# A change to a kernel

A Trainium2 kernel in raw Bass. Each change is traced through the code before it is run; then its result is given, and at the end why.

## The inputs

The reference program's inputs, by name, type and shape:

~~~text
x: float32 [3125, 128]
src: int32 [103125]
dst: int32 [103125]
edge_attr_64: float32 [103125, 64]
L0_gnn_W1: float32 [128, 128]
L0_gnn_b1: float32 [128]
L0_gnn_W2: float32 [128, 128]
L0_gnn_b2: float32 [128]
L1_gnn_W_in: float32 [128, 128]
L1_gnn_b_in: float32 [128]
L1_gnn_W_out: float32 [128, 128]
L1_gnn_b_out: float32 [128]
L1_gnn_w_ih: float32 [384, 256]
L1_gnn_w_hh: float32 [384, 128]
L1_gnn_b_ih: float32 [384]
L1_gnn_b_hh: float32 [384]
L2_gnn_u: float32 [64, 64]
L2_gnn_w1: float32 [256, 256]
L2_gnn_b1: float32 [256]
L2_gnn_w2: float32 [256, 256]
L2_gnn_b2: float32 [256]
L2_gnn_w3: float32 [256, 128]
L2_gnn_b3: float32 [128]
L3_gnn_Ws0: float32 [128, 256]
L3_gnn_Wn0: float32 [128, 256]
L3_gnn_b0: float32 [256]
L3_gnn_Ws1: float32 [256, 128]
L3_gnn_Wn1: float32 [256, 128]
L3_gnn_b1: float32 [128]
~~~

## The kernel

This version passes the check below. Parts that the changes do not touch are left out, as marked.

~~~python
from contextlib import ExitStack
import concourse.bass as bass
from concourse import mybir
F32 = mybir.dt.float32
F32R = mybir.dt.float32r
BF16 = mybir.dt.bfloat16
FP16 = mybir.dt.float16
U8 = mybir.dt.uint8
I32 = mybir.dt.int32
ALU = mybir.AluOpType
ACT = mybir.ActivationFunctionType
AX = mybir.AxisListType
N = 3125
E = 103125
D = 128
DE = 64
LO, HI = 125, 25
# ... lines 18 to 25 left out
QL = 126
# ... lines 27 to 42 left out
CH = 392
NC = 8
NP = CH * NC
# ... lines 46 to 57 left out
FLAG_FROM = 13
# ... lines 59 to 63 left out
def gnn_program(nc, x, src, dst, edge_attr, p, out):
    with ExitStack() as ctx:
# ... lines 66 to 71 left out
        xT = sb("xT", [D, NP], F32)
        eaT = sb("eaT", [D, NP], F32)
        rowb = sb("rowb", [D, NP], F32)
        wa = sb("wa", [D, HI * D], F32)
        wb = sb("wb", [D, HI * D], F32)
# ... lines 77 to 87 left out
        mean_w = sb("mean_w", [D, 1], F32)
        cols = sb("cols", [D, 32], F32)
# ... lines 90 to 105 left out
        bank = [ctx.enter_context(nc.psum_tensor(f"bank{i}", [128, 512], F32)) for i in range(8)]
# ... lines 107 to 110 left out
        before = free[:, 0:GP * NS * 2].bitcast(BF16).rearrange("p (g b) -> p g b", g=GP)
# ... lines 112 to 160 left out
        one_bf = wb[:, 6 * TE * DE:6 * TE * DE + 1].bitcast(BF16)[:, 0:1]
        upper = [a[:, :].bitcast(BF16).rearrange("p (w h) -> p w h", h=2) for a in oh_dst_row]
        ea_in = [a[:, r * TE * DE:(r + 1) * TE * DE].rearrange("p (j f) -> p j f", j=TE)
                 for a, n in ((wb, 6), (rowb[:, 2 * nd:], RE - 6)) for r in range(n)]
        w_order = [f"wih{i}" for i in range(6)] + [f"whh{i}" for i in range(3)]
        wt = {n: wl1[:, (i + 3) * D:(i + 4) * D] for i, n in enumerate(w_order)}
        gate_w = wl1[:, 3 * D:9 * D]
        gate_pairs = gate_w.rearrange("p (g k n) -> p g k n", g=3, k=2)
        wt["L0_gnn_W1"], wt["L0_gnn_W2"] = wl3[:, 0:D], wl3[:, D:2 * D]
# ... lines 170 to 176 left out
        ws1 = wl3[:, 512:768].rearrange("p (k n) -> p k n", k=2)
        wn1 = wl3[:, 768:1024].rearrange("p (k n) -> p k n", k=2)
        def late(h, a, n):
            return counts_all[:, h, RAW_AT + 4 * a:RAW_AT + 4 * (a + n)].bitcast(F32)
        bias_w = late(22, 0, 2 * D).rearrange("p (k n) -> p k n", k=2)
        BIAS_AT, PARTS = 96, 3
        bias_rows = slice(BIAS_AT, BIAS_AT + 2 * PARTS)
        bias_f = eaT[bias_rows, 0:3 * D]
        bias_part = wb[bias_rows, 14 * D:17 * D].bitcast(BF16)[:, 0:3 * D]
        bias_bf = wl1[bias_rows, 0:3 * D].bitcast(BF16)[:, 0:3 * D]
        has_edges = eaT[bias_rows, :].bitcast(BF16)[:, 0:NP]
        edge_rows = eaT[bias_rows, :].bitcast(BF16)[:, NP:2 * NP]
        raw_ih = counts_all[:, 19:22, RAW_AT:RAW_AT + 8 * D].bitcast(F32)
        raw_hh = counts_all[:, 19:22, RAW_AT + 8 * D:RAW_AT + 12 * D].bitcast(F32)
        raw = [late(18, 0, D), late(18, D, D)] + [late(19 + w // 2, w % 2 * D, D) for w in range(6)] + [late(19 + g, 2 * D, D) for g in range(3)]
        C_B1, C_B2, C_BIH, C_BHH, C_L2B1, C_L2B2, C_L2B3, C_L3B0, C_L3B1, C_U, C_L2BU = \
            0, 1, 2, 5, 8, 10, 12, 13, 15, 16, 17
        C_BR, C_BZ, C_EPS = 19, 20, 21
        C_BN, C_BF, FOLD_AT = 28, 29, 400
        C_BIN, C_BOUT, C_MIN, C_MOUT, C_MID, C_LOW = 22, 23, 24, 25, 26, 27
# ... lines 197 to 202 left out
        g_bad = small[:, 6:7]
# ... lines 204 to 206 left out
        g_flag_lists = small[0:1, 4:5].bitcast(I32)
# ... lines 208 to 243 left out
        def chunk(c):
            return slice(c * CH, (c + 1) * CH) if isinstance(c, int) else bass.ds(c * CH, CH)
# ... lines 246 to 323 left out
        def wait_back_all(eng, i, k=NGR - 1):
            for b in {k, max(k - 1, 0)}:
                wait_back(eng, i, b)
# ... lines 327 to 352 left out
        def flag_of_odd(eng):
            eng.wait_ge(s["flag_odd"], 2)
            return eng.value_load(g_flag_odd, min_val=0, max_val=1)
# ... lines 356 to 358 left out
        def flag_of_lists(eng):
            eng.wait_ge(s["flag_lists"], 2)
            return eng.value_load(g_flag_lists, min_val=0, max_val=1)
        def general_sources(pool, k, taken, after):
            source, target = GENERAL[k]
            with pool.If(taken):
# ... lines 365 to 373 left out
                else:
# ... lines 375 to 381 left out
                    nc.gpsimd.nop().then_inc(g_sem(k, "table_made"), 1)
                pool.wait_ge(g_sem(k, "table_made"), 2 * turn(k) + 2)
                with pool.Fori(0, EPP) as j:
# ... lines 385 to 389 left out
                    elif source != "ones":
                        pool.dma_start(g_idx, source.rearrange("(p e) -> p e", p=LO)[:, bass.ds(j, 1)]).then_inc(g_loaded[k], 16)
                        pool.wait_ge(g_loaded[k], j * 32 + 32)
                        pool.nop().then_inc(s["g_idx_seen"], 1)
# ... lines 394 to 416 left out
        def general_products(pe, k, taken, after, again=None):
# ... lines 418 to 446 left out
        def _(sp):
# ... lines 448 to 461 left out
            for e in range(NE):
# ... lines 463 to 473 left out
                if e >= X_FROM and (e - X_FROM) % X_EVERY == 0 and (e - X_FROM) // X_EVERY <= PAIRS:
                    h = (e - X_FROM) // X_EVERY * 2
                    a, n = h * LO, min(2, HI - h)
                    sp.dma_start(wa[:LO, h * D:(h + n) * D], x[a:a + n * LO, :].rearrange("(p r) f -> p (r f)", r=n)).then_inc(s["x_in"], 16)
            deg_row = deg_d.rearrange("(a n) -> a n", a=1)
            sent = SENT * 2 * LO
            sp.wait_ge(s["ea_kept"], -(-sent // (EW * EB)))
            sp.dma_start(deg_row[:, 0:sent], eaT[DE:DE + 1, 0:sent]).then_inc(s["deg_out"], 16)
# ... lines 482 to 486 left out
            with sp.If(flag_of_lists(sp)):
                sp.wait_ge(s["a_kept"], 1)
                sp.dma_start(deg_d.rearrange("(a n) -> a n", a=1), eaT[DE:DE + 1, :]).then_inc(s["deg_again"], 16)
                sp.wait_ge(s["deg_again"], 16)
                degrees_to_tiles(s["deg_again"])
            sp.wait_ge(s["fold_kept"], 3)
            sp.wait_ge(s["bias_split"], 4)
            sp.dma_start(gate_w_d, gate_w).then_inc(s["ws_out"], 16)
            sp.dma_start(eaT[DE:2 * DE, :], eaT[0:DE, :]).then_inc(s["ea_twice"], 16)
# ... lines 496 to 501 left out
            sp.wait_ge(s["gates_done"], 4 * NC - 2)
            sp.dma_start(l2w2, p["L2_gnn_w2"].rearrange("(k p) n -> p k n", k=2)).then_inc(s["l2w_in"], 16)
            with sp.If(flag_of_odd(sp)):
                sp.wait_ge(s["gates_done"], 4 * NC)
                sp.dma_start(eaT[DE:2 * DE, :], eaT[0:DE, :]).then_inc(s["ea_twice"], 16)
# ... lines 507 to 516 left out
            with sp.If(flag_of(sp)):
                sp.wait_ge(s["g_redo"], R_NODES + 8)
                for k, (g, n) in enumerate(GROUPS):
                    sp.dma_start(rows_of_out(k), wb[:LO, g * D:(g + n) * D]).then_inc(s["out_again"], 16)
                sp.wait_ge(s["out_again"], 16 * NGR)
        @block.gpsimd
        def _(pool):
# ... lines 524 to 532 left out
            nc.gpsimd.memset(mean_w[:, :], 1.0 / D).then_inc(s["const_made"], 1)
            nc.gpsimd.memset(cols[:, C_EPS:C_EPS + 1], EPS).then_inc(s["const_made"], 1)
            nc.gpsimd.memset(g_bad, 0.0)
            nc.gpsimd.memset(ones_bf, 1.0).then_inc(s["const_made"], 1)
            nc.gpsimd.memset(eaT[:, N:NP], 0.0).then_inc(s["pad_made"], 1)
# ... lines 538 to 556 left out
            for q in range(NQ):
                pool.wait_ge(s["idx_made"], q + 1)
                for k, ids in enumerate((dst, src)):
                    nc.gpsimd.indirect_dma_start(lists_i[:, (2 * q + k) * SLOTS:(2 * q + k + 1) * SLOTS], None, ids.rearrange("(e a) -> e a", a=1),
                                                 bass.IndirectOffsetOnAxis(list_idx[:QL, q:q + 1], 0)).then_inc(list_in[q], 16)
# ... lines 562 to 581 left out
        def _(act):
            def col_load(c, ap, n):
                act.dma_start(cols[0:ap.shape[0] // n, c:c + n], ap.rearrange("(k p) -> p k", k=n)).then_inc(s["w_in"], 16)
# ... lines 585 to 600 left out
            act.dma_start(wt["L0_gnn_W1"], p["L0_gnn_W1"]).then_inc(s["w_in"], 16)
            act.dma_start(wt["L0_gnn_W2"], p["L0_gnn_W2"]).then_inc(s["w_in"], 16)
            act.wait_ge(s["const_made"], 7)
            nc.scalar.activation(small[:, 10:11], mean_w[:, :], ACT.Copy)
            def keep_lists(q):
# ... lines 606 to 608 left out
                nc.scalar.activation(lo_list[:, a:b, :], turned[0].rearrange("p j c -> p c j")[:, 0:QL, :], ACT.Copy).then_inc(s["list_kept"], 1)
# ... lines 610 to 628 left out
            def keep_edges(g):
                ne = len(edge_blocks(g))
                act.wait_ge(s["apart_made"], g + 1)
                nc.scalar.activation(eaT[0:DE + 1, EB * g * EW:(EB * g + ne) * EW], bank[5 + g % 2][0:DE + 1, FOLDED_AT:FOLDED_AT + ne * EW], ACT.Copy).then_inc(s["ea_kept"], 1)
            xn = wa[:LO, :].rearrange("p (h f) -> p h f", h=HI)
            def keep_x(i):
                g, n = GROUPS[i]
                act.wait_ge(s["xt_made"], i + 1)
                nc.scalar.activation(at_nodes(xT[:, g * LO:(g + n) * LO], n), by_node(bank[7][:, 0:n * LO], n), ACT.Copy).then_inc(s["xt_kept"], 1)
# ... lines 638 to 641 left out
            def keep_fold(i):
                if i < 3:
# ... lines 644 to 646 left out
                    if i == 2:
                        nc.scalar.activation(cols[:, C_BF:C_BF + 3], bank[7][:, FOLD_AT:FOLD_AT + 3], ACT.Copy).then_inc(s["fold_kept"], 1)
# ... lines 649 to 651 left out
                if i == 3:
                    nc.scalar.activation(bias_f, bank[7][bias_rows, 0:3 * D], ACT.Copy).then_inc(s["bias_kept"], 1)
                else:
                    g, n = ((0, 4), (4, 2))[i - 4]
                    nc.scalar.activation(wl1[:, (3 + g) * D:(3 + g + n) * D], bank[7][:, 0:n * D], ACT.Copy).then_inc(s["fold_kept"], 1)
# ... lines 657 to 695 left out
            def widen_set(q, pair, h, u):
# ... lines 697 to 699 left out
                nc.scalar.activation(set_buffer(u, m), counts[:, SETS[u][0]:sum(SETS[u]), chunk(c)], ACT.Copy).then_inc(s["set_a_ready"], 1)
# ... lines 701 to 712 left out
            def deviations(i, part):
                n = n_place(i, part)
                act.wait_ge(s["norm_var"], parts_until(i, part))
                nc.scalar.activation(n["sd"], n["var"], ACT.Sqrt, bias=cols[:LO, C_EPS:C_EPS + 1], scale=1.0 / D).then_inc(s["norm_sd"], 1)
# ... lines 717 to 727 left out
            def keep_back(i, k):
                g, n = GROUPS[k]
                act.wait_ge(s["norm_back"], NGR * i + k + 1)
                nc.scalar.activation(at_nodes(xT[:, g * LO:(g + n) * LO], n), by_node(bank[BACK_BANK[i][k]][:, 0:n * LO], n), ACT.Copy).then_inc(s["xt_a"], 1)
# ... lines 732 to 746 left out
            def hidden_state(c, done):
                nc.scalar.activation(wa[:, chunk(c)], wb[:, chunk(c)], ACT.Relu, bias=cols[:, C_B1:C_B1 + 1]).then_inc(s[done], 1)
            for c in range(1, NC):
                widen_set(0, c // 2, c % 2, 1)
                act.wait_ge(s["sum_kept"], c)
# ... lines 752 to 762 left out
            act.wait_ge(s["sum_kept"], NC)
# ... lines 764 to 778 left out
            with act.If(taken):
                act.wait_ge(s["g_redo"], R_TILES + 4)
                nc.scalar.activation(n_whole("sd")[:, 0:20], n_whole("var")[:, 0:20], ACT.Sqrt, bias=cols[:LO, C_EPS:C_EPS + 1], scale=1.0 / D).then_inc(s["g_redo"], 1)
# ... lines 782 to 802 left out
            for c in range(NC):
                act.wait_ge(s["gates_done"], 4 * c + 1)
                if c >= 2:
                    act.wait_ge(s["gate_y"], c - 1)
                nc.scalar.activation(gate_place(c, 0), bank[0][:, 0:CH], ACT.Sigmoid, bias=cols[:, C_BR:C_BR + 1]).then_inc(s["gate_r"], 1)
                act.wait_ge(s["gates_done"], 4 * c + 2)
                nc.scalar.activation(gate_place(c, 1), bank[1][:, 0:CH], ACT.Sigmoid, bias=cols[:, C_BZ:C_BZ + 1], scale=-1.0).then_inc(s["gate_z"], 1)
# ... lines 810 to 814 left out
                nc.scalar.activation(gate_place(c, 3), gate_place(c, 2), ACT.Tanh, bias=cols[:, C_BN:C_BN + 1]).then_inc(s["gate_n"], 1)
# ... lines 816 to 881 left out
            with act.If(taken):
                act.wait_ge(s["g_redo"], R_NODES + 4)
                nc.scalar.activation(n_whole("sd"), n_whole("var"), ACT.Sqrt, bias=cols[:LO, C_EPS:C_EPS + 1], scale=1.0 / D).then_inc(s["g_redo"], 1)
        @block.vector
        def _(dve):
# ... lines 887 to 890 left out
            nc.vector.tensor_scalar(last_dst, g_last, 0.5, 1.0 / BW, ALU.add, ALU.mult).then_inc(s["dve_w"], 1)
            dve.wait_ge(s["dve_w"], landed.next())
            def compare(q0, q1):
                for g in range(GP):
                    nc.vector.tensor_scalar(before[:, g, q0:q1], block_no[:, q0:q1], last_dst[:, g:g + 1], None, ALU.is_gt).then_inc(s["before_made"], 1)
            def list_starts(q):
                b, at_q = (0, 0) if q == 0 else (1, Q_AT[q] - QL)
                nc.vector.scalar_tensor_tensor(picked[:, q * QL:(q + 1) * QL], bank[b][:QL, at_q:at_q + QL], float(GE), ident[:QL, :QL],
                                               ALU.mult, ALU.mult, accum_out=first_edge[:, q:q + 1]).then_inc(s["dve_w"], 1)
                dve.wait_ge(s["dve_w"], landed.next())
                nc.vector.tensor_scalar(list_idx[:QL, q:q + 1], first_edge[:, q:q + 1], float(E - SLOTS), None, ALU.min).then_inc(s["idx_made"], 1)
            def edge_starts(b):
# ... lines 903 to 905 left out
                nc.vector.tensor_scalar(starts_f[:, e0:e1], bank[b][0:1, first:q1 - q0:BW], float(GE), float(E - ECAP), ALU.mult, ALU.min).then_inc(s["dve_w"], 1)
# ... lines 907 to 910 left out
            def make_lists(q):
# ... lines 912 to 914 left out
                nc.vector.tensor_scalar(half_i, l_src, -0.5, 0.5, ALU.add, ALU.mult).then_inc(s["dve_w"], 1)
                nc.vector.tensor_scalar(hi_i, l_src, 0.5 - LO, 0.5 / LO, ALU.add, ALU.mult).then_inc(s["dve_w"], 1)
                nc.vector.tensor_scalar(dst_25, l_dst, float(HI), key_base[:QL, q:q + 1], ALU.mult, ALU.add).then_inc(s["dve_w"], 1)
# ... lines 918 to 921 left out
                nc.vector.scalar_tensor_tensor(dst_25, hi_i, 2.0, dst_25, ALU.mult, ALU.add).then_inc(s["dve_w"], 1)
# ... lines 923 to 927 left out
                nc.vector.scalar_tensor_tensor(src_odd, half_i, -2.0, l_src, ALU.mult, ALU.add).then_inc(s["dve_w"], 1)
                nc.vector.scalar_tensor_tensor(list_bf[:, q % 2, 0, :], hi_i, -float(LO), half_i, ALU.mult, ALU.add).then_inc(s["list_made"], 1)
# ... lines 930 to 938 left out
            nc.vector.tensor_tensor(unsorted, dst_i, dst_next, ALU.is_gt).then_inc(s["dve_w"], 1)
            dve.wait_ge(s["dve_w"], landed.n + 1)
            nc.vector.tensor_reduce(g_bad[:LO, :], unsorted, AX.X, ALU.max).then_inc(s["dve_w"], 1)
# ... lines 942 to 951 left out
            nc.vector.scalar_tensor_tensor(spans[:, 1:NE + 1], ends_f[:, 1:NE + 1], float(GE), starts_f[:, 0:NE], ALU.mult, ALU.subtract).then_inc(s["dve_w"], 1)
# ... lines 953 to 958 left out
            nc.vector.scalar_tensor_tensor(g_bad[0:1, :], g_most[0:1, :], float(ECAP), g_bad[0:1, :], ALU.is_gt, ALU.max).then_inc(s["dve_w"], 1)
            landed.next()
            for g in range(NGP):
                r, n = g % 2, blocks_of(g)
                b0 = g * GB
                dve.wait_ge(s["list_kept"], 2 * min((b0 + n - 1) // QL, NQ - 1) + 2)
# ... lines 965 to 983 left out
                if g == NQ:
                    nc.vector.tensor_tensor(crowded[:QL, :], lists_i.rearrange("p (q s) -> p q s", q=NQ)[:, :, SLOTS - 1], past_block[:QL, :],
                                            ALU.is_lt).then_inc(s["dve_w"], 1)
                    dve.wait_ge(s["dve_w"], landed.next())
                    nc.vector.scalar_tensor_tensor(crowded[:QL, :], list_idx[:QL, :], float(E - SLOTS), crowded[:QL, :], ALU.is_ge, ALU.is_lt).then_inc(s["dve_w"], 1)
                    dve.wait_ge(s["dve_w"], landed.next())
                    nc.vector.tensor_tensor(past_two[:QL, :], lists_i.rearrange("p (q s) -> p q s", q=NQ)[:, :, D], past_two[:QL, :],
                                            ALU.is_lt).then_inc(s["dve_w"], 1)
                    dve.wait_ge(s["dve_w"], landed.next())
                    nc.vector.tensor_tensor(crowded[:QL, :], crowded[:QL, :], past_two[:QL, :], ALU.max).then_inc(s["dve_w"], 1)
                    dve.wait_ge(s["dve_w"], landed.next())
# ... lines 995 to 1003 stand in the diff
                if g >= 2:
                    dve.wait_ge(s["ea_made"], EB * (g - 1))
                r0 = es[0] % RD
                nc.vector.scalar_tensor_tensor(oh_dst[r][:, 0:ne * TE, :],
                                               dst_e[:, r0:r0 + ne, :].rearrange("p e (j a) -> p (e j) a", a=1).to_broadcast([128, ne * TE, EW]), -float(EB * g * EW),
# ... lines 1009 to 1014 left out
            nc.vector.memset(xT[:, N:NP], 0.0).then_inc(s["pads_made"], 1)
# ... lines 1016 to 1019 left out
            general_one_hots(dve, 0, bad_lists, lambda c: nc.vector.tensor_copy(eaT[0:DE + 1, chunk(c)], bank[c][0:DE + 1, 0:CH]))
# ... lines 1021 to 1028 left out
            nc.vector.tensor_scalar(g_most[:LO, :], g_most[:LO, :], 120.0, None, ALU.is_gt).then_inc(s["dve_w"], 1)
            landed.next()
            dve.wait_ge(s["dve_w"], landed.next())
            nc.vector.tensor_tensor(g_any[:QL, :], g_most[:QL, :], g_bad[:QL, :], ALU.max).then_inc(s["flag_part"], 1)
            dve.wait_ge(s["sqrt_made"], 1)
            nc.vector.tensor_tensor(dis_col[:, :], dis_col[:, :], dis_tmp[:, :], ALU.mult).then_inc(s["dve_w"], 1)
# ... lines 1035 to 1037 left out
            def scaled_nodes(*groups):
                for g, n in [GROUPS[k] for k in groups]:
                    nc.vector.tensor_tensor(xn[:, g:g + n, :], xn[:, g:g + n, :],
                                            dis_col[:, g:g + n].rearrange("p (h a) -> p h a", a=1).to_broadcast([LO, n, D]),
                                            ALU.mult).then_inc(s["nodes_made"], 1)
            def low_nodes(*groups):
                for i in groups:
                    g, n = GROUPS[i]
                    dve.wait_ge(s["f_hi_made"], i + 1)
                    nc.vector.tensor_tensor(f_lo[:, g:g + n, :], xn[:, g:g + n, :], f_hi[:, g:g + n, :].bitcast(F32),
                                            ALU.subtract).then_inc(s["f_lo_made"], 1)
            scaled_nodes(0)
            dve.wait_ge(s["flag_made"], 1)
            nc.vector.tensor_scalar(g_flag, bank[3][0:1, 0:1], 0.0, None, ALU.is_gt).then_inc(s["flag_made"], 1)
            scaled_nodes(1)
            def conv(q, pair, off, u):
                m = off * 3 + u // 2
                dve.wait_ge(s["set_d_used"], pair * 6 + (24 * q + m + 1))
                nc.vector.tensor_copy(set_buffer(u, m), counts[:, SETS[u][0]:sum(SETS[u]), chunk(pair * 2 + off)]).then_inc(s["set_d_ready"], 1)
# ... lines 1057 to 1061 left out
            nc.vector.tensor_tensor(dis_rest, dis_col[:, :], dis_part[:, 0, :], ALU.subtract).then_inc(s["dis_split"], 1)
# ... lines 1063 to 1065 left out
            nc.vector.tensor_tensor(dis_part[:, 2, :], dis_rest, dis_part[:, 1, :], ALU.subtract).then_inc(s["dis_split"], 1)
# ... lines 1067 to 1070 left out
            scaled_nodes(2, 3)
            low_nodes(2)
            conv(0, 0, 0, 2)
            low_nodes(3)
            scaled_nodes(4)
# ... lines 1076 to 1082 stand in the diff
                nc.vector.tensor_reduce(cols[:, C_MID:C_MID + 1], ident[:, BIAS_AT:BIAS_AT + 2 * PARTS].rearrange("p (k n) -> p k n", k=2)[:, :, 1:3], AX.XY, ALU.add)
# ... lines 1084 to 1095 stand in the diff
                    if squared:
                        nc.vector.tensor_tensor(rowb[:, chunk(c)], rowb[:, chunk(c)], rowb[:, chunk(c)], ALU.mult).then_inc(s["rowb_sq"], 1)
                        dve.wait_ge(s["rowb_sq"], c + 1)
                    dve.wait_ge(s["set_d_used"], pair * 6 + (24 * q + 3 * off + 3 + 2))
                    kept = dest(c) if callable(dest) else dest[:, chunk(c)]
                    nc.vector.tensor_tensor(kept, bank[off][:, 0:CH], rowb[:, chunk(c)], ALU.mult).then_inc(s["sum_kept"], 1)
                def body(pair, last):
                    for h in range(2):
                        if first_last or h or not isinstance(pair, int) or pair:
                            conv(q, pair, h, 4)
                        ahead = not (last and h == 1)
                        if ahead:
                            conv(q, pair, h + 1, 0)
                        elif then is not None:
                            conv(then, 0, 0, 0)
                        if early is not None:
                            early(pair * 2 + h)
                        keep(pair, h)
                        if ahead:
                            conv(q, pair, h + 1, 2)
                        if more is not None:
                            dve.wait_ge(s["sum_kept"], pair * 2 + (NC * q + h + 1))
# ... lines 1118 to 1125 left out
            def lower_halves(i, groups=range(NGR)):
                for k in groups:
                    g, n = GROUPS[k]
                    dve.wait_ge(s["f_hi_made"], i * NGR + k + 1)
                    nc.vector.tensor_tensor(f_lo[:, g:g + n, :], bank[4 + k % 4][:LO, 0:n * D].rearrange("p (h f) -> p h f", h=n),
                                            f_hi[:, g:g + n, :].bitcast(F32), ALU.subtract).then_inc(s["f_lo_made"], 1)
# ... lines 1132 to 1140 left out
            def variances(i, part):
# ... lines 1142 to 1148 left out
                nc.vector.tensor_tensor(n["gap"], n["gap"], n["gap"], ALU.mult).then_inc(s["dve_w"], 1)
                dve.wait_ge(s["dve_w"], landed.next())
                nc.vector.scalar_tensor_tensor(n["var"], n["gap"], D / 4.0, n["var"], ALU.mult, ALU.add).then_inc(s["norm_var"], 1)
            def scales(i, part):
# ... lines 1153 to 1156 left out
                nc.vector.scalar_tensor_tensor(n["shift"], n["sum"], -0.5, n["scale"], ALU.mult, ALU.mult).then_inc(s["norm_scale"], 1)
# ... lines 1158 to 1168 left out
            def keep_back(i, k):
                g, n = GROUPS[k]
                dve.wait_ge(s["norm_back"], NGR * i + k + 1)
                nc.vector.tensor_copy(at_nodes(xT[:, g * LO:(g + n) * LO], n), by_node(bank[BACK_BANK[i][k]][:, 0:n * LO], n)).then_inc(s["xt_d"], 1)
            def low_part(i, q, k):
                g, n = GROUPS[k]
                dve.wait_ge(s["f_hi_made"], q * NGR + k + 1)
                nc.vector.tensor_tensor(f_lo[:, g:g + n, :], z_group(i, k), f_hi[:, g:g + n, :].bitcast(F32), ALU.subtract).then_inc(s["f_lo_made"], 1)
# ... lines 1177 to 1203 left out
            def all_looked():
# ... lines 1205 to 1213 left out
                nc.vector.tensor_scalar(g_flag_odd, bank[2][0:1, 0:1], 0.0, None, ALU.is_gt).then_inc(s["flag_odd"], 1)
# ... lines 1215 to 1218 left out
            def state_times_factor(c, kept, done):
                dve.wait_ge(s[kept], c + 1)
                nc.vector.tensor_tensor(wa[:, chunk(c)], wa[:, chunk(c)], rowb[:, chunk(c)], ALU.mult).then_inc(s[done], 1)
            def states_again():
                nc.vector.tensor_copy(set_buffer(0, 0), counts[:, SETS[0][0]:sum(SETS[0]), chunk(0)])
                for c in range(NC - 1):
                    state_times_factor(c, "fm_again", "fm_again_f")
            def early_states(c):
                look(0, c)
# ... lines 1228 to 1235 stand in the diff
                    state_times_factor(c - 1, "fm_kept", "fm_more")
            flags = []
            neighbour_sum(0, wb, then=1, unrolled=True, early=early_states)
            taken = flags[0]
            dve.wait_ge(s["sum_kept"], NC)
            sum_times_factor(1, wb, states_again)
# ... lines 1242 to 1246 left out
            def with_input(c):
                return nc.vector.scalar_tensor_tensor(wa[:, chunk(c)], wb[:, chunk(c)], cols[:, C_B2:C_B2 + 1], xT[:, chunk(c)], ALU.add, ALU.add)
            def general_with_input(c):
                nc.vector.tensor_tensor(wb[:, chunk(c)], bank[c][:, 0:CH], rowb[:, chunk(c)], ALU.mult).then_inc(s["g_redo"], 1)
# ... lines 1251 to 1267 left out
            def input_added(c):
                nc.vector.scalar_tensor_tensor(wa[:, chunk(c)], tmp[:, 2, :], cols[:, C_B2:C_B2 + 1], xT[:, chunk(c)], ALU.add, ALU.add).then_inc(s["y_made"], 1)
            neighbour_sum(1, lambda c: tmp[:, 2, :], input_added, 2, unrolled=True, early=first_norm)
            general_one_hots(dve, 2, taken, general_with_input)
            with dve.If(taken):
                nc.vector.tensor_copy(set_buffer(0, 0), counts[:, SETS[0][0]:sum(SETS[0]), chunk(0)]).then_inc(s["g_redo"], 1)
# ... lines 1274 to 1287 left out
                nc.vector.tensor_tensor(gap, gap, gap, ALU.mult).then_inc(s["g_redo"], 1)
                dve.wait_ge(s["g_redo"], R_TILES + 3)
                nc.vector.scalar_tensor_tensor(var, gap, D / 4.0, var, ALU.mult, ALU.add).then_inc(s["g_redo"], 1)
# ... lines 1291 to 1293 left out
                nc.vector.scalar_tensor_tensor(shift, total, -0.5, scale, ALU.mult, ALU.mult).then_inc(s["g_redo"], 1)
# ... lines 1295 to 1321 left out
            dve.wait_ge(s["fold_kept"], 3)
            nc.vector.tensor_tensor(cols[:, C_BR:C_BZ + 1], cols[:, C_BIH:C_BIH + 2], cols[:, C_BHH:C_BHH + 2], ALU.add).then_inc(s["dve_w"], 1)
            nc.vector.tensor_tensor(cols[:, C_BN:C_BN + 1], cols[:, C_BIH + 2:C_BIH + 3], cols[:, C_BF + 2:C_BF + 3], ALU.add)
            dve.wait_ge(s["dve_w"], landed.next())
            nc.vector.tensor_tensor(cols[:, C_BR:C_BZ + 1], cols[:, C_BR:C_BZ + 1], cols[:, C_BF:C_BF + 2], ALU.add).then_inc(s["dve_w"], 1)
            dve.wait_ge(s["dve_w"], landed.next())
            nc.vector.tensor_scalar(cols[:, C_BZ:C_BZ + 1], cols[:, C_BZ:C_BZ + 1], -1.0, None, ALU.mult).then_inc(s["dve_w"], 1)
# ... lines 1329 to 1331 left out
            odd_kind = flag_of_odd(dve)
            general_one_hots(dve, 4, odd_kind, lambda c: nc.vector.tensor_copy(wb[:, chunk(c)], bank[c][:, 0:CH]))
            with dve.If(odd_kind):
                dve.wait_ge(s["ea_twice"], 16)
                nc.vector.tensor_scalar(edge_rows, rowb[bias_rows, :], cols[bias_rows, C_MIN:C_MIN + 1], None, ALU.mult).then_inc(s["odd_w"], 1)
                dve.wait_ge(s["odd_w"], 1)
                nc.vector.scalar_tensor_tensor(edge_rows, wb[bias_rows, 0:NP], cols[bias_rows, C_MOUT:C_MOUT + 1], edge_rows, ALU.mult, ALU.add).then_inc(s["odd_w"], 1)
                dve.wait_ge(s["odd_w"], 2)
                nc.vector.tensor_scalar(wb[:, 0:NP], wb[:, 0:NP], 1.0, None, ALU.max).then_inc(s["odd_w"], 1)
                dve.wait_ge(s["odd_w"], 3)
                nc.vector.reciprocal(wb[:, 0:NP], wb[:, 0:NP]).then_inc(s["odd_w"], 1)
# ... lines 1343 to 1345 left out
                nc.vector.tensor_tensor(cols[:, C_BR:C_BZ + 1], cols[:, C_BIH:C_BIH + 2], cols[:, C_BHH:C_BHH + 2], ALU.add).then_inc(s["odd_w"], 1)
                dve.wait_ge(s["odd_w"], 5)
                nc.vector.tensor_scalar(cols[:, C_BZ:C_BZ + 1], cols[:, C_BZ:C_BZ + 1], -1.0, None, ALU.mult).then_inc(s["odd_w"], 1)
# ... lines 1349 to 1351 left out
            for c in range(NC):
                dve.wait_ge(s["gates_done"], 4 * c + 3)
                dve.wait_ge(s["gate_r"], c + 1)
                nc.vector.scalar_tensor_tensor(gate_place(c, 2), bank[3][:, 0:CH], cols[:, C_BHH + 2:C_BHH + 3], gate_place(c, 0), ALU.add, ALU.mult).then_inc(s["gate_h"], 1)
                if c == 6:
                    scales(1, 0)
                dve.wait_ge(s["gates_done"], 4 * c + 4)
# ... lines 1359 to 1362 left out
                if c == 5:
                    variances(1, 0)
                    dve.wait_ge(s["l2_bias"], 1)
                    nc.vector.tensor_tensor(cols[:, C_L2BU:C_L2BU + 2], cols[:, C_L2B1:C_L2B1 + 2], bank[7][:, 0:2], ALU.add).then_inc(s["bu_made"], 1)
# ... lines 1367 to 1372 left out
                nc.vector.tensor_tensor(gate_place(c, 0), gate_place(c, 3), xT[:, chunk(c)], ALU.subtract).then_inc(s["dve_w"], 1)
                dve.wait_ge(s["dve_w"], landed.next())
                nc.vector.tensor_tensor(gate_place(c, 0), gate_place(c, 0), gate_place(c, 1), ALU.mult).then_inc(s["dve_w"], 1)
                dve.wait_ge(s["dve_w"], landed.next())
                nc.vector.scalar_tensor_tensor(wa[:, chunk(c)], xT[:, chunk(c)], 2.0, gate_place(c, 0), ALU.mult, ALU.add).then_inc(s["gate_y"], 1)
# ... lines 1378 to 1441 left out
            def general_with_state(c):
                nc.vector.tensor_tensor(wa[:, chunk(c)], bank[c][:, 0:CH], rowb[:, chunk(c)], ALU.mult).then_inc(s["g_redo"], 1)
# ... lines 1444 to 1460 left out
            def result(c):
                nc.vector.tensor_tensor(wa[:, chunk(c)], wa[:, chunk(c)], tmp[:, 1 + c % 2, :], ALU.add).then_inc(s["y_made"], 1)
# ... lines 1463 to 1469 left out
            with dve.If(taken):
                for c in range(NC):
                    dve.wait_ge(s["g_redo"], R_SUMS + NC)
                    nc.vector.scalar_tensor_tensor(wa[:, chunk(c)], bank[c][:, 0:CH], cols[:, C_L3B1:C_L3B1 + 1], wa[:, chunk(c)], ALU.add, ALU.add).then_inc(s["g_redo"], 1)
# ... lines 1474 to 1485 left out
                nc.vector.tensor_tensor(n_whole("gap"), n_whole("gap"), n_whole("gap"), ALU.mult).then_inc(s["g_redo"], 1)
                dve.wait_ge(s["g_redo"], R_NODES + 3)
                nc.vector.scalar_tensor_tensor(n_whole("var"), n_whole("gap"), D / 4.0, n_whole("var"), ALU.mult, ALU.add).then_inc(s["g_redo"], 1)
# ... lines 1489 to 1491 left out
                nc.vector.scalar_tensor_tensor(n_whole("shift"), n_whole("sum"), -0.5, n_whole("scale"), ALU.mult, ALU.mult).then_inc(s["g_redo"], 1)
# ... lines 1493 to 1499 left out
        def _(pe):
            mm = nc.tensor.matmul
            pe.nop().then_inc(s["set_d_used"], 2)
            pe.nop().then_inc(s["set_a_used"], 1)
            pe.wait_ge(s["const_made"], 7)
            for b, (q0, q1) in enumerate(INDEX_BANKS):
                for g in range(GP):
                    pe.wait_ge(s["before_made"], GP * b + g + 1)
                    last = mm(bank[b][:, 0:q1 - q0], ones_bf[:LO, :].to_broadcast([LO, D]), before[:, g, q0:q1], start=g == 0, stop=g == GP - 1)
                last.then_inc(s["before_summed"], 1)
            def transpose_lists(q):
# ... lines 1511 to 1513 left out
                for k in range(2):
                    pe.wait_ge(s["list_made"], 2 * q + k + 1)
                    for j in range(2):
                        last = nc.tensor.transpose(flat[:, (2 * k + j) * 128:(2 * k + j) * 128 + QL], list_bf[:, q % 2, k, j * 128:(j + 1) * 128],
                                                   ident_bf[:QL, :QL])
                    last.then_inc(s["list_t"], 1)
            def fold_quads(g):
                pe.wait_ge(s["apart_kept"], g + 1)
                for k in range(len(edge_blocks(g))):
                    last = mm(bank[5 + g % 2][0:DE + 1, FOLDED_AT + k * EW:FOLDED_AT + (k + 1) * EW], apart[:, g % 2, k, :], fold[:, 0:EW], start=True, stop=True)
                last.then_inc(s["apart_made"], 1)
            xn = wa[:LO, :].rearrange("p (h f) -> p h f", h=HI)
            def x_turned(i):
# ... lines 1527 to 1533 stand in the diff
                    last = nc.tensor.transpose(bank[7][:, h * LO:(h + 1) * LO], xn[:, g + h, :], ident[:LO, :LO])
                last.then_inc(s["xt_made"], 1)
            def x_times_w(i):
                g, n = GROUPS[i]
                if i == 0:
                    pe.wait_ge(s["w_in"], 14 * 16)
                pe.wait_ge(s["xt_kept"], i + 1)
                for h in range(n):
                    last = mm(bank[7][:LO, h * D:(h + 1) * D], xT[:, tile_nodes(g + h)], wt["L0_gnn_W1"], start=True, stop=True)
                last.then_inc(s["xw_made"], 1)
            def fold_step(i):
# ... lines 1545 to 1547 left out
                elif i < 4:
                    pe.wait_ge(s["raw_kept"], i)
                    if i == 3:
                        pe.wait_ge(s["fold_kept"], 1)
                        pe.wait_ge(s["bias_w_made"], 1)
                else:
                    pe.wait_ge(s["bias_kept"], 1)
                    pe.wait_ge(s["fold_kept"], i - 3)
# ... lines 1556 to 1574 left out
            for g in range(NGP):
# ... lines 1576 to 1578 left out
                for u, (ug, i, n) in enumerate(UNITS):
# ... lines 1580 to 1583 left out
                    for b in range(n):
                        keys = oh_key[r][:, (i + b) // 2, :, :, (i + b) % 2].rearrange("p m k -> p (m k)")
                        mm(bank[u % UB][:, b * BK:(b + 1) * BK], oh_lo[r][:, i + b, :, 0], keys[:, 0:BK], start=True, stop=False)
                        if g == NGP - 1:
                            mm(bank[u % UB][:, b * BK:b * BK + 2 * HI], oh_lo[r][:, i + b, :, 1],
                               oh_last[:, (i + b) // 2, :, :, (i + b) % 2].rearrange("p m k -> p (m k)"), start=False, stop=False)
                        last = mm(bank[u % UB][:, b * BK + 2 * HI:(b + 1) * BK], oh_lo[r][:, i + b, :, 1], keys[:, BK:NK * HI], start=False, stop=True)
# ... lines 1591 to 1594 left out
                if g >= 2:
                    pe.wait_ge(s["ea_kept"], g - 1)
                pe.wait_ge(ea_ready[r], 16 * edges_of_side(g))
                for k, e in enumerate(edge_blocks(g)):
                    for j in range(TE):
                        quad = 32 * (j % 4)
                        at = (k * TE + j) * EW
                        mm(bank[5 + r][quad:quad + 32, k * (DE + 1):k * (DE + 1) + DE], oh_dst_row[r][:, at:at + 32], ea_in[e % RE][:, j, :], start=(j < 4), stop=(j >= 4))
                    for j in range(TE):
                        quad = 32 * (j % 4)
                        at = (k * TE + j) * EW
                        last = mm(bank[5 + r][quad:quad + 32, k * (DE + 1) + DE:(k + 1) * (DE + 1)], upper[r][:, at:at + 32, 1], one_bf, start=(j < 4), stop=(j >= 4))
                    last.then_inc(s["ea_made"], 1)
                if g:
                    fold_quads(g - 1)
                if 0 <= g - FOLD_FROM < FOLD_STEPS:
# ... lines 1611 to 1619 stand in the diff
            fold_quads(NGP - 1)
            pe.wait_ge(s["ea_kept"], NGP)
            for h in range(2 * SENT, HI):
                last = mm(bank[7][:LO, h:h + 1], eaT[DE:DE + 1, tile_nodes(h)], ident[DE:DE + 1, DE:DE + 1], start=True, stop=True)
            last.then_inc(s["deg_turned"], 1)
            pe.wait_ge(s["unit_kept"], NU)
            pe.nop().then_inc(s["g_used"], 1)
            pe.nop().then_inc(s["o_used"], 1)
            pe.nop().then_inc(s["a_used"], 1)
            general_products(pe, 0, bad_lists, [("xt_kept", NGR)])
            pe.wait_ge(s["flag_part"], 2)
            mm(bank[3][0:1, 0:1], g_any[:QL, :], mean_w[:QL, 0:1], start=True, stop=True).then_inc(s["flag_made"], 1)
# ... lines 1632 to 1673 left out
            def wait_bank(q, t, h):
                v = NC * q + h - 1
                if v >= 0:
                    pe.wait_ge(s["sum_kept"], t * 2 + v)
                elif t:
                    pe.wait_ge(s["sum_kept"], t * 2 + v)
# ... lines 1680 to 1747 left out
            general_products(pe, 1, taken, [("sum_kept", NC), ("fm_more", NC - 1)], tiles_again)
# ... lines 1749 to 1759 left out
            general_products(pe, 2, taken, [("sum_kept", 2 * NC), ("norm_scale", 2), ("norm_za", scaled_count(0, 3))])
# ... lines 1761 to 1773 left out
                    back_group(0, c - 1)
            for c in range(NC):
                if c == NC - 1:
                    pe.wait_ge(s["odd_made"], 1)
# ... lines 1778 to 1793 stand in the diff
                        pe.wait_ge(s["gate_r"], c)
                    input_gates(c, 0, two_sums)
                    if c:
                        pe.wait_ge(s["gate_z"], c)
                    else:
                        pe.wait_ge(s["sum_kept"], 3 * NC)
# ... lines 1800 to 1806 stand in the diff
                    if c in (2, 3, 4):
                        node_group(1, c - 2, "gate_y", chunks_for[c - 2])
                    if c == 4:
                        pe.wait_ge(s["l2w_in"], 80)
                        for m in range(2):
                            last = mm(bank[7][:, m:m + 1], l2w1u[:, m * D:(m + 1) * D], cols[0:DE, C_U:C_U + 1], start=True, stop=True)
                        last.then_inc(s["l2_bias"], 1)
                    if c == NC - 1:
                        back_group(1, 0)
                        node_group(1, 3, "gate_y", chunks_for[3])
                        back_group(1, 1)
            def inputs_there():
# ... lines 1819 to 1830 stand in the diff
                inputs_there()
                gates(False)
            def hidden1(c):
                if c >= 1:
                    pe.wait_ge(s["l2_b1"], c)
                wait_back(pe, 1, ((c + 1) * CH - 1) // (4 * LO))
                for m in range(2):
                    mm(bank[m][:, 0:CH], l2w1x[:, m * D:(m + 1) * D], xT[:, chunk(c)], start=True, stop=False)
                if c == 0:
                    pe.wait_ge(s["ea_twice"], 16)
                mm(bank[0][:, 0:CH], l2w1a[:, 0:D], eaT[0:DE, chunk(c)], start=False, stop=True)
                mm(bank[1][:, 0:CH], l2w1b, eaT[DE:2 * DE, chunk(c)], start=False, stop=True).then_inc(s["l2_h1"], 1)
            def hidden2(c):
# ... lines 1844 to 1848 left out
                for m in range(2):
                    for k in range(2):
                        last = mm(bank[2 + m][:, 0:CH], l2w2[:, k, m * D:(m + 1) * D], l2_hidden(0, c, k), start=(k == 0), stop=(k == 1))
# ... lines 1852 to 1896 left out
            for c in range(NC):
                pe.wait_ge(s["sum_kept"], 4 * NC)
# ... lines 1899 to 1954 left out
~~~

## The check

Each version is built for the chip and then run in the instruction-level simulator with its race detector on. The run must end, and the outputs must be finite and agree with the reference within bounds. A version can fail by a data race, a semaphore race, a deadlock, NaN or inf, wrong values, a read of memory that it has not written, or a refusal by the build. The simulator fills memory that was never written with NaN and refuses most reads of bytes that still belong to an earlier tile. The race detector takes semaphore waits and drains, with what follows from them, as order. Queue order serves between TensorE's matmuls and transposes, except in the row-tile case below; on another engine it does not order a compute instruction's write after an earlier compute instruction's read, whatever the distance. It also counts as data races, when nothing orders them, two engines on one PSUM bank and 32-partition quadrant, reads included; two matmuls from different row tiles of one tiling mode into one bank and quadrant; and two Pool instructions in which different Q7 cores both read or both write the same 16 partitions, the cores being counted from each operand's start partition. A wait on an engine's compute instruction covers its earlier compute instructions. Most reads of SBUF or PSUM bytes last written under another tensor's name are refused, padding included.

## Change 1, to the kernel above

~~~diff
--- before.py
+++ after.py
@@ -995,9 +995,9 @@
                     nc.vector.tensor_reduce(g_most[:QL, :], crowded[:QL, :], AX.X, ALU.max).then_inc(s["dve_w"], 1)
                     dve.wait_ge(s["dve_w"], landed.next())
                     nc.vector.tensor_tensor(g_bad[:QL, :], g_bad[:QL, :], g_most[:QL, :], ALU.max).then_inc(s["flag_part"], 1)
-                if g == FLAG_FROM + 1:
+                if g == FLAG_FROM + 3:
                     dve.wait_ge(s["flag_lists"], 1)
-                    nc.vector.tensor_scalar(g_flag_lists, bank[5][0:1, 400:401], 0.0, None, ALU.is_gt).then_inc(s["flag_lists"], 1)
+                    nc.vector.tensor_scalar(g_flag_lists, bank[7][0:1, 0:1], 0.0, None, ALU.is_gt).then_inc(s["flag_lists"], 1)
                 es = edge_blocks(g)
                 ne = len(es)
                 dve.wait_ge(dst_ready[g % 3], 16 * sum(len(edge_blocks(i)) for i in range(g % 3, g + 1, 3)))
@@ -1076,7 +1076,7 @@
             low_nodes(4)
             scaled_nodes(5, 6)
             low_nodes(5, 6)
-            def bias_parts():
+            def bias_masks():
                 dve.wait_ge(s["const_made"], 7)
                 for m, a in ((C_MIN, BIAS_AT), (C_MOUT, BIAS_AT + PARTS)):
                     nc.vector.tensor_reduce(cols[:, m:m + 1], ident[:, a:a + PARTS], AX.X, ALU.add)
@@ -1084,12 +1084,13 @@
                 nc.vector.tensor_reduce(cols[:, C_LOW:C_LOW + 1], ident[:, BIAS_AT + 2:BIAS_AT + 2 * PARTS:PARTS], AX.X, ALU.add).then_inc(s["masks_made"], 1)
                 dve.wait_ge(s["bias_kept"], 1)
                 dve.wait_ge(s["masks_made"], 1)
-                mid, low = cols[bias_rows, C_MID:C_MID + 1], cols[bias_rows, C_LOW:C_LOW + 1]
-                for m in (mid, low):
-                    nc.vector.tensor_copy(bias_part, bias_f).then_inc(s["bias_split"], 1)
-                    dve.wait_ge(s["bias_split"], 1 if m is mid else 3)
-                    nc.vector.scalar_tensor_tensor(bias_f if m is mid else bias_bf, bias_part, m, bias_f, ALU.mult, ALU.subtract).then_inc(s["bias_split"], 1)
-                    dve.wait_ge(s["bias_split"], 2 if m is mid else 4)
+            def bias_part_taken(k):
+                m = cols[bias_rows, (C_MID, C_LOW)[k]:(C_MID, C_LOW)[k] + 1]
+                dve.wait_ge(s["bias_split"], 2 * k)
+                nc.vector.tensor_copy(bias_part, bias_f).then_inc(s["bias_split"], 1)
+                dve.wait_ge(s["bias_split"], 2 * k + 1)
+                nc.vector.scalar_tensor_tensor((bias_f, bias_bf)[k], bias_part, m, bias_f, ALU.mult, ALU.subtract).then_inc(s["bias_split"], 1)
+                dve.wait_ge(s["bias_split"], 2 * k + 2)
             def neighbour_sum(q, dest, more=None, then=None, unrolled=False, first_last=True, squared=False, early=None):
                 def keep(pair, off):
                     c = pair * 2 + off
@@ -1228,8 +1229,10 @@
                 if c == 0:
                     dve.wait_ge(s["row_kept"], NGR)
                     dve.wait_ge(s["pads_made"], 2)
-                if c == 1:
-                    bias_parts()
+                if c == 4:
+                    bias_masks()
+                if c in (5, 6):
+                    bias_part_taken(c - 5)
                 if c == 3:
                     flags.append(flag_of(dve))
                 if c:
@@ -1527,7 +1530,7 @@
                 g, n = GROUPS[i]
                 if i == 0:
                     pe.wait_ge(s["x_in"], 16 * (PAIRS + 1))
-                    pe.wait_ge(s["fold_kept"], 3)
+                    pe.wait_ge(s["flag_lists"], 2)
                 else:
                     pe.wait_ge(s["xw_kept"], i)
                 for h in range(n):
@@ -1611,9 +1614,9 @@
                     fold_step(g - FOLD_FROM)
                 if g == FLAG_FROM:
                     pe.wait_ge(s["flag_part"], 1)
-                    pe.wait_ge(s["ea_kept"], g)
-                    mm(bank[5][0:1, 400:401], g_bad[:QL, :], mean_w[:QL, 0:1], start=True, stop=True).then_inc(s["flag_lists"], 1)
-                if g == FLAG_FROM + 2:
+                    pe.wait_ge(s["fold_kept"], 3)
+                    mm(bank[7][0:1, 0:1], g_bad[:QL, :], mean_w[:QL, 0:1], start=True, stop=True).then_inc(s["flag_lists"], 1)
+                if g == FLAG_FROM + 5:
                     bad_lists = flag_of_lists(pe)
                 if 0 <= g - X_STEPS < 2 * NGR:
                     (x_turned, x_times_w)[(g - X_STEPS) % 2]((g - X_STEPS) // 2)
@@ -1778,16 +1781,21 @@
                     mm(bank[2][0:1, 0:1], g_odd[:LO, :], mean_w[:LO, 0:1], start=True, stop=True).then_inc(s["flag_odd"], 1)
                 sum_chunk(2, c // 2, c % 2, back_in_sum, looking=True)
             general_products(pe, 3, taken, [("sum_kept", 3 * NC), ("xt_a", 4), ("xt_d", 3)])
-            odd_kind = flag_of_odd(pe)
             def input_gates(c, g, two_sums):
-                last = mm(bank[g][:, 0:CH], wt[f"wih{2 * g}"], wa[:, chunk(c)], start=True, stop=not two_sums and g == 2)
+                ahead = c == 0 and g == 0
+                last = mm(bank[g][:, 0:CH], wt[f"wih{2 * g}"], wa[:, chunk(c)], start=not ahead, stop=not two_sums and (g == 2 or ahead))
                 if two_sums:
                     mm(bank[g][:, 0:CH], wt[f"wih{2 * g + 1}"], wb[:, chunk(c)], start=False, stop=False)
-                if g < 2:
+                if g < 2 and not ahead:
                     last = mm(bank[g][:, 0:CH], wt[f"whh{g}"], xT[:, chunk(c)], start=False, stop=not two_sums)
                 if two_sums:
                     last = mm(bank[g][:, 0:CH], bias_bf[:, g * D:(g + 1) * D], has_edges[:, chunk(c)], start=False, stop=True)
                 last.then_inc(s["gates_done"], 1)
+            def first_own_products():
+                wait_back_all(pe, 0)
+                pe.wait_ge(s["sum_kept"], 3 * NC - 1)
+                mm(bank[3][:, 0:CH], wt["whh2"], xT[:, chunk(0)], start=True, stop=True)
+                mm(bank[0][:, 0:CH], wt["whh0"], xT[:, chunk(0)], start=True, stop=False)
             def gates(two_sums):
                 for c in range(NC):
                     if c:
@@ -1800,7 +1808,10 @@
                     input_gates(c, 1, two_sums)
                     if c:
                         pe.wait_ge(s["gate_h"], c)
-                    mm(bank[3][:, 0:CH], wt["whh2"], xT[:, chunk(c)], start=True, stop=True).then_inc(s["gates_done"], 1)
+                    if c:
+                        mm(bank[3][:, 0:CH], wt["whh2"], xT[:, chunk(c)], start=True, stop=True).then_inc(s["gates_done"], 1)
+                    else:
+                        pe.nop().then_inc(s["gates_done"], 1)
                     if c:
                         pe.wait_ge(s["gate_t"], c)
                     input_gates(c, 2, two_sums)
@@ -1819,12 +1830,15 @@
                 pe.wait_ge(s["ws_made"], 1)
                 pe.wait_ge(s["sum_kept"], 3 * NC - 1)
                 wait_back_all(pe, 0)
+            first_own_products()
+            odd_kind = flag_of_odd(pe)
             with pe.If(odd_kind):
                 inputs_there()
                 pe.wait_ge(s["sum_kept"], 3 * NC)
                 for k in ODD:
                     general_products(pe, k, None, [])
                 pe.wait_ge(s["ws_again"], 16)
+                first_own_products()
                 gates(True)
                 pe.wait_ge(s["ea_twice"], 32)
             with pe.Else():
~~~

### Trace

1. Hunks in order.
 - DVE flag read: moves from g=14 to g=16, and from `bank[5][0:1, 400:401]` to `bank[7][0:1, 0:1]`.
 - `bias_parts` is split into `bias_masks` (cols, masks_made) and `bias_part_taken(k)` (bias_part in wb, bias_f in eaT, bias_bf in wl1, bias_split).
 - `early_states`: the bias work moves from c=1 to c=4, 5 and 6.
 - `x_turned(0)`: waits flag_lists 2 in place of fold_kept 3.
 - PE flag product: goes to bank 7 after fold_kept 3; the PE flag load moves from g=15 to g=18.
 - `input_gates`: c=0, g=0 becomes a continuation. `first_own_products` writes banks 3 and 0.
 - `gates`: the c=0 bank 3 product becomes `pe.nop()` with a gates_done increment.
 - Tail: `first_own_products()` is called before the odd flag load, and again inside the If.

2. Flag in bank 7. Could the fold evacuation still be reading it? PE waits `fold_kept, 3` before the product, and the last keep_fold copies carry those increments. DVE waits `flag_lists, 1` and raises it to 2. `x_turned(0)` waits 2 before it overwrites bank 7. The reader and both writers are ordered.

3. Can that handshake deadlock? DVE at g=16 reads the flag before its own ea_made wait. At g=15 it has waited `EB * 14`, which is PE groups 0 to 13. PE issues the flag product at g=13, after that group's ea_made increments. X_STEPS, FOLD_FROM and ACT's order of keep_fold stand in omitted lines, so closure rests on those. No printed line shows a cycle. PE's load at g=18 comes after DVE can have reached g=16.

4. Masks. `bias_masks` at c=4 waits masks_made 1 and bias_kept 1. The part calls at c=5 and c=6 therefore find the masks complete. bias_split runs:
 - k=0: wait 0, copy gives 1, wait 1, subtract gives 2, wait 2.
 - k=1: wait 2, copy gives 3, wait 3, subtract gives 4, wait 4.
 SP's `wait_ge(s["bias_split"], 4)` is still met. The semaphore chain closes.

5. Where does bias_part live? `bias_part = wb[bias_rows, 14 * D:17 * D].bitcast(BF16)[:, 0:3 * D]`. The start is fp32 column 14*128 = 1792. The length is 384 bf16, or 192 fp32 columns, so it covers wb columns 1792 to 1983 on partitions 96 to 101.
 The sum under way is `neighbour_sum(0, wb, ...)`, whose keep writes `dest[:, chunk(c)]`. With CH=392:
 - chunk 0 is 0..391.
 - chunk 4 is 1568..1959.
 - chunk 5 is 1960..2351.
 - chunk 7 is 2744..3135.
 bias_part shares columns 1792..1959 with chunk 4 and 1960..1983 with chunk 5.

6. Order in `body`: `early(pair * 2 + h)` precedes `keep(pair, h)`. Before the change, the scratch was used at c=1, ahead of keep(4), so chunk 4's sums later replaced it. Now:
 - pair 2, h=0: early(4) runs the masks, then keep(4) writes wb[:, 1568:1960] and raises sum_kept to 5.
 - pair 2, h=1: early(5) calls `bias_part_taken(0)`, whose first write is `nc.vector.tensor_copy(bias_part, bias_f)`. It lands on 168 columns of the sums just kept.

7. Who reads those sums? ACT's `hidden_state` does: `nc.scalar.activation(wa[:, chunk(c)], wb[:, chunk(c)], ACT.Relu, ...)`. Its loop waits `sum_kept, c`, so chunk 4 is ready for it at sum_kept 5, exactly when DVE goes on to early(5). Does DVE wait for that activation first? The completion wait is in `state_times_factor`, `dve.wait_ge(s[kept], c + 1)`. At c=5, `state_times_factor(4, "fm_kept", "fm_more")` would wait fm_kept 5, but it stands under `if c:` after the `if c in (5, 6)` call. The preceding early(4) waited only fm_kept 4, which covers chunk 3.

8. Could another wait imply it? In the part call the waits are bias_split 0, 1 and 2, all DVE's own. The conv calls before early(5) wait on PE:
 - u=4 of chunk 5: pair*6 + m + 1 = 12+5+1 = 18.
 - u=0 of chunk 6: 12+6+1 = 19.
 With the initial 2, 19 means 17 uses: 15 for chunks 0 to 4 and two for chunk 5, which are u=0 and u=2. PE may need ACT's u=1 set for chunk 5 there, but ACT issues `widen_set(0, c // 2, c % 2, 1)` before `act.wait_ge(s["sum_kept"], c)`, so it precedes the chunk 4 activation. keep(5)'s stronger wait of 20 comes after early(5). `look(0, c)` has omitted lines, but nothing printed there orders ACT's read. The DVE write and ACT read are unordered. The copy also follows keep(4)'s DVE write to the same bytes; no sum_kept 5 wait is printed, but the wait for 19 orders that pair, since it counts PE's use of chunk 5's u=2 set, which DVE converts after keep(4). The VectorE page of the Trainium skill says the DRAIN after every DVE op does not make a same-engine dependency safe.

9. Values: if the copy lands before the activation, partitions 96 to 101 of nodes 1792..1959 receive packed bf16 bias bits. That is wrong data as well. At c=6 the k=1 copy also touches columns 1960..1983 of kept chunk 5, before `state_times_factor(5)` waits fm_kept 6.

10. Early own products. Bank 0 was last read at chunk 6 of sum 2, and `sum_kept, 3 * NC - 1` covers it. `wait_back_all` covers the xT copies. Bank 0 keeps its written bits until the product with `start=not ahead`, so whh0 and wih0 add up. In the odd branch `first_own_products()` restarts both banks.

11. The nop. At c=0, gates_done gets an increment from the product of bank 0, one from bank 1, then `pe.nop().then_inc(s["gates_done"], 1)`, with no wait on those products between. The Trainium skill's PSUM page says a nop's increment may fire while a matmul is in flight. ACT's wait for 1 could then be met by the nop. This is a possible semaphore race, but much later, after sum 2.

12. Ranking: the scratch now written over live wb chunk 4, against ACT's hidden_state read, is met first, in sum 0, and no printed wait orders it. Wrong values are its consequence, and the nop comes later. The forecast is a data race on wb at early_states c=5.

Verdict before the run: it fails with a data race (chance of passing: 4 in 100).

### Result

The version failed with a data race.

~~~text
RaceCondition: Single-core race (core 0)
WRITE(wb) without proper synchronization with prior op READ(wb) which is Activation instruction #402, but this WRITE is only synchronized with Activation instructions through #401.
Prior Instruction I-2858 : ACT Activation wait:S[sum_kept]>=5 out=[dt.float32@wa_set+1568:[[3200, 128], [1, 392]]] in=[dt.float32@wb_set+1568:[[3200, 128], [1, 392]], dt.float32@cols_set:[[32, 128], [1, 1]], 1, 0] func=ActivationFunctionType.Relu  update:S[fm_kept]++1
Current Instruction I-3975 : DVE TensorCopy wait:S[bias_split]>=0 out=[dt.bfloat16@wb_set+617984:[[6400, 6], [1, 384]]] in=[dt.float32@eaT_set+301056:[[3136, 6], [1, 384]]]  update:S[bias_split]++1
~~~

## Trying a fix

Steps 5 to 8 found it: I-3975 is step 6's copy; I-2858, Activation #402 at column 1568, is step 7's read, beyond the covered #401. Both parts must precede keep(4), so they move to c=3 and 4. Step 11's nop gets a wait for gates_done 2.

~~~diff
--- before.py
+++ after.py
@@ -1230,8 +1230,8 @@
                     dve.wait_ge(s["row_kept"], NGR)
                     dve.wait_ge(s["pads_made"], 2)
-                if c == 4:
+                if c == 2:
                     bias_masks()
-                if c in (5, 6):
-                    bias_part_taken(c - 5)
+                if c in (3, 4):
+                    bias_part_taken(c - 3)
                 if c == 3:
                     flags.append(flag_of(dve))
@@ -1812,4 +1812,5 @@
                         mm(bank[3][:, 0:CH], wt["whh2"], xT[:, chunk(c)], start=True, stop=True).then_inc(s["gates_done"], 1)
                     else:
+                        pe.wait_ge(s["gates_done"], 2)
                         pe.nop().then_inc(s["gates_done"], 1)
                     if c:
~~~

At c=4 `early` still precedes keep(4), so the scratch holds no sum yet, and the last wait for bias_split 4 finishes its use before keep(4) writes there. The work stays spread over three chunks. The wait for gates_done 2 counts only products already issued, so it cannot block. The remaining risk is the early products of banks 3 and 0, which now run ahead of ws_made and, in the taken branch, of other waits. Chance of passing: 72 in 100.

The patched version passed the check.

The pass confirms that both parts fit before chunk 4's sums are kept; the patched version was not run on a chip. This cures the fault, giving up the later places at c=4 to 6. "Both parts must precede keep(4)" is too strong: the `fm_kept` waits in `state_times_factor` could also order them. No run tested the nop's wait alone.

## Why change 1 failed

The deciding rule, from the check and the message, is that a write must be ordered after another engine's earlier read of the same bytes, by semaphore waits or drains and what follows from them. At c=1 the scratch was still free, and chunk 4's sums replaced it later; that protected the passing kernel. The Trainium skill's architecture page calls unsynchronised access a real hazard, so a chip could feed bias bits to the Relu (not run).

The trace in hindsight. The forecast was right, by the real cause. Steps 5 to 8 decided it: column overlap, `early` before `keep`, and `fm_kept` known only to 4. Step 8's last sentence is too wide: the VectorE page speaks of a same-engine read after a write, while the copy after `keep` of chunk 4 is a write after a write. The message bears out step 8's reading that the left-out `look` adds no order.

Step 3 rested on left-out fold and transpose steps. The patched version keeps that flag handshake and passed, which settles it for the simulator.

Step 11's possible second fault, `pe.nop().then_inc(s["gates_done"], 1)`, was not reached by the failing run. The patched version keeps the nop, behind a wait for `gates_done` 2, so whether the bare nop would have failed the check stays open. The rule that step 11 quotes makes the bare nop a hazard on a chip (not run). Step 10 did not close bank 3's earlier readers by name; the pass settles them for the simulator.

To carry over. When a step using borrowed scratch is moved in a loop, recompute which chunks of the host buffer the scratch overlaps, and check for each that the scratch's use is ordered before that chunk is written or after its last reader.
